# A change to a kernel

A Trainium2 kernel in raw Bass. Each change is traced through the code before it is run; then its result is given, and at the end why.

## The inputs

The reference program's inputs, by name, type and shape:

~~~text
x: float32 [3125, 128]
src: int32 [50000]
dst: int32 [50000]
edge_type_16: int32 [50000]
L0_gnn_eps: float32 [1]
L0_gnn_W1: float32 [128, 128]
L0_gnn_b1: float32 [128]
L0_gnn_W2: float32 [128, 128]
L0_gnn_b2: float32 [128]
L1_gnn_bases: float32 [8, 128, 128]
L1_gnn_coefficients: float32 [16, 8]
L1_gnn_w_self: float32 [128, 128]
~~~

## The kernel

This version passes the check below.

~~~python
import numpy as np
import concourse.bass as bass
from concourse import mybir
from contextlib import ExitStack
F32 = mybir.dt.float32
F16 = mybir.dt.float16
BF16 = mybir.dt.bfloat16
I32 = mybir.dt.int32
ALU = mybir.AluOpType
ACT = mybir.ActivationFunctionType
AX = mybir.AxisListType
N_NODES, N_EDGES, D, N_REL, N_BASES = 3125, 50000, 128, 16, 8
P = 128
TILES = 25
NP = N_NODES // TILES
DIV_MUL, DIV_SHIFT = 5243, 17
BUCKETS = -(-TILES // 2)
WIDE = 2 * NP
EC = 400
EP = N_EDGES // EC
SORTS = [(0, 0, 144, 8, 5), (0, 144, 256, 11, 4), (1, 0, 400, 4, 6)]
COLS = [cols for _, _, cols, _, _ in SORTS]
GROUP = [group for *_, group, _ in SORTS]
GROUPS = [groups for *_, groups in SORTS]
RING = [a * b for a, b in zip(GROUP, GROUPS)]
MOST = [(EP * cols + BUCKETS * (P - 1)) // P for cols in COLS]
ROUNDS = [-(-most // ring) for most, ring in zip(MOST, RING)]
CHUNKS = [rounds * ring for rounds, ring in zip(ROUNDS, RING)]
CHUNKS_BEFORE = [sum(CHUNKS[:s]) for s in range(3)]
COLS_BEFORE = [sum(COLS[:s]) for s in range(3)]
WIDEST = max(CHUNKS)
HOTS = [10, 11, 12]
assert all(ring % hots == 0 for ring, hots in zip(RING, HOTS))
GROW = [-(-group // 4) * 4 for group in GROUP]
BATCH = 8
BATCH_BUFS = 2
BESIDE_ROUNDS = [0, 4, 6]
PER_ROUND = [0] + [COLS[s] // (BATCH * BESIDE_ROUNDS[s]) // BATCH_BUFS * BATCH_BUFS for s in (1, 2)]
AHEAD = [COLS[s] // BATCH - BESIDE_ROUNDS[s] * PER_ROUND[s] for s in range(3)]
BATCHES_BEFORE = [c // BATCH for c in COLS_BEFORE]
assert all(n % BATCH_BUFS == 0 for n in PER_ROUND) and all(c % BATCH == 0 for c in COLS)
BIG = 1000.0
BANK = 512
BT = BANK // D
NBANK = -(-TILES // BT)
SPLIT = 112
EPS = 1e-5
BASES_FIRST = 6
Z_LAG = 6
def build(nc, x, src, dst, etype, eps, W1, b1, W2, b2, bases, coef, w_self, out):
    ctx = ExitStack()
    with ctx:
        def sb(name, shape, dt):
            return ctx.enter_context(nc.sbuf_tensor(name, shape, dt))
        def sem(name):
            return ctx.enter_context(nc.semaphore(name))
        h_table = nc.dram_tensor("h_table", [N_NODES, D], F32).ap()
        z_table = nc.dram_tensor("z_table", [N_NODES * N_REL, D], F32).ap()
        iota_i = sb("iota_i", [P, BANK], I32)
        pidx_i = sb("pidx_i", [P, 4], I32)
        iota_f = sb("iota_f", [P, BANK], F32)
        iota_h = sb("iota_h", [P, BANK], F16)
        iota_run = sb("iota_run", [P, P, BATCH], F16)
        pidx = sb("pidx", [P, 4], F32)
        ident = sb("ident", [P, P], F32)
        before = sb("before", [P, P], F32)
        ones = sb("ones", [P, P], F32)
        zeros_h = sb("zeros_h", [P, P], F16)
        w1_sb = sb("w1_sb", [D, D], F32)
        w2_sb = sb("w2_sb", [D, D], F32)
        ws_sb = sb("ws_sb", [D, D], F32)
        wsT = sb("wsT", [D, D], F32)
        b1_sb = sb("b1_sb", [D, 1], F32)
        b2_sb = sb("b2_sb", [NP, 1, D], F32)
        eps1 = sb("eps1", [P, 1], F32)
        coef_sb = sb("coef_sb", [P, N_REL * N_BASES], F32)
        bases_sb = sb("bases_sb", [D, N_BASES, D], F32)
        w_rel = sb("w_rel", [D, N_REL, D], F32)
        ends_i = [sb("dst_i", [EP, EC], I32), sb("src_i", [EP, EC], I32)]
        dst_i, src_i = ends_i
        type_i = sb("type_i", [EP, EC], I32)
        t0 = sb("t0", [EP, EC], I32)
        t1 = sb("t1", [EP, EC], I32)
        low_i = sb("low_i", [EP, EC], I32)
        bucket_h = sb("bucket_h", [EP, EC], F16)
        row_i = sb("row_i", [EP, EC], I32)
        scratch = sb("scratch", [P, BUCKETS * EC // 2], F32)
        member_flat = scratch[0:EP, :].bitcast(BF16)
        s0, s1, s2 = (scratch[:, i * WIDEST:(i + 1) * WIDEST].bitcast(I32) for i in range(3))
        pad_f = scratch[:, 3 * WIDEST:4 * WIDEST]
        spare = sb("spare", [P, 8736], F32)
        pos_i = sb("pos_i", [EP, EC], I32)
        chunk_f = [sb(f"chunk_f{l}", [EP, EC], F32) for l in range(2)]
        place_h = [sb(f"place_h{l}", [EP, EC], F16) for l in range(2)]
        code_a = [sb(f"code_a{l}", [EP, EC], F16) for l in range(2)]
        code_b = [sb(f"code_b{l}", [EP, EC], F32) for l in range(2)]
        count = sb("count", [EP, BUCKETS], F32)
        lower = sb("lower", [EP, BUCKETS], F32)
        adjust = sb("adjust", [EP, BUCKETS], F32)
        need_i = sb("need_i", [P, BUCKETS], I32)
        need_f = sb("need_f", [P, BUCKETS], F32)
        upto = sb("upto", [P, BUCKETS], F32)
        le_scr = sb("le_scr", [P, BUCKETS], F32)
        tile_of = sb("tile_of", [P, 4], F32)
        tile_off = [sb(f"tile_off{s}", [1, ROUNDS[s] * GROUPS[s], GROW[s]], I32) for s in range(3)]
        chunk_hot = sb("chunk_hot", [EP, BATCH_BUFS, BATCH, WIDEST], F16)
        place_hot = sb("place_hot", [EP, BATCH_BUFS, P, BATCH], F16)
        place_val_a = sb("place_val_a", [EP, BATCH_BUFS, P, BATCH], F16)
        place_val_b = sb("place_val_b", [EP, BATCH_BUFS, BATCH, P], F16)
        row_of = [sb(f"row_of{s}", [P, CHUNKS[s]], I32) for s in range(3)]
        key_of = [sb(f"key_of{s}", [P, CHUNKS[s]], F32) for s in range(3)]
        row_stage = sb("row_stage", [P, max(GROUPS), max(GROUP)], I32)
        gathered = sb("gathered", [P, max(RING), D], F32)
        node_hot = sb("node_hot", [P, max(HOTS), WIDE], F32)
        x_sb = sb("x_sb", [NP, TILES, D], F32)
        h_sb = sb("h_sb", [NP, TILES, D], F32)
        stats = sb("stats", [NP, TILES, 6], F32)
        mv = sb("mv", [NP, TILES, 2], F32)
        sd = sb("sd", [NP, TILES], F32)
        rstd = sb("rstd", [NP, TILES], F32)
        row_sum = sb("row_sum", [NP, TILES], F32)
        square_sum = sb("square_sum", [NP, TILES], F32)
        neg_mean = sb("neg_mean", [NP, TILES, 1], F32)
        rstd0 = sb("rstd0", [NP, TILES, 1], F32)
        epsc = sb("epsc", [P, 1], F32)
        w_part = gathered[:, 0:N_REL, :]
        z_stage = spare[0:NP, 0:4 * 1024].rearrange("p (s n) -> p s n", s=4)
        h2T = spare[:, 4096:4096 + TILES * NP]
        featT = spare[:, 7224:7724]
        hidT = spare[:, 7724:8224]
        y_sum = spare[0:NP, 8224:8224 + BT * D].rearrange("p (t d) -> p t d", d=D)
        ps = ctx.enter_context(nc.psum_tensor("ps", [P, 8, BANK], F32))
        psf = ps[:, :, :].rearrange("p b c -> p (b c)")
        LASTB = NBANK - 1
        USED = (TILES - BT * LASTB) * D
        pre_ps = ps[0:EP, 7, 448:448 + BUCKETS]
        tot_ps = ps[:, 7, 480:480 + BUCKETS]
        room = BANK - USED
        sort_regions = []
        for w in CHUNKS:
            parts = [(0, 0, w, ps[:, 7, 0:w]), (1, 0, min(w, room), ps[:, LASTB, USED:USED + min(w, room)])]
            if w > room:
                parts.append((1, room, w, ps[:, 7, w:w + w - room]))
            sort_regions.append(parts)
        ld_edge, ld_type, ld_x, ld_w, ld_c = sem("ld_edge"), sem("ld_type"), sem("ld_x"), sem("ld_w"), sem("ld_c")
        iota_done = sem("iota_done")
        consts_done = sem("consts_done")
        v = sem("v")
        a = sem("a")
        count_ready = sem("count_ready")
        prefix_done = sem("prefix_done")
        tileof_ready = sem("tileof_ready")
        tilerow_done = sem("tilerow_done")
        toff_ready = sem("toff_ready")
        place_ready = sem("place_ready")
        batch_ready = sem("batch_ready")
        val_ready = sem("val_ready")
        batch_used = sem("batch_used")
        sorted_read = sem("sorted_read")
        decoded = sem("decoded")
        staged = [[sem(f"staged{l}_{g}") for g in range(GROUPS[l])] for l in range(3)]
        begun = sem("begun")
        got = [[sem(f"got{l}_{g}") for g in range(GROUPS[l])] for l in range(3)]
        nhot_ready = sem("nhot_ready")
        nhot_used = sem("nhot_used")
        var_ready = sem("var_ready")
        sd_ready = sem("sd_ready")
        rstd0_ready = sem("rstd0_ready")
        centred = sem("centred")
        norm_ready = sem("norm_ready")
        h_ready = sem("h_ready")
        h_stored = sem("h_stored")
        rst_ready = sem("rst_ready")
        featT_ps = sem("featT_ps")
        featT_ready = sem("featT_ready")
        hid_ps = sem("hid_ps")
        hid_ready = sem("hid_ready")
        y_ps = sem("y_ps")
        y_used = sem("y_used")
        h2T_ps = sem("h2T_ps")
        h2T_ready = sem("h2T_ready")
        wsT_ps = sem("wsT_ps")
        wsT_ready = sem("wsT_ready")
        wrel_ready = sem("wrel_ready")
        z_ps = sem("z_ps")
        z_even, z_odd = sem("z_even"), sem("z_odd")
        z_stored = [sem(f"z_stored{s}") for s in range(4)]
        self_ps = sem("self_ps")
        self_used = sem("self_used")
        out_ready = sem("out_ready")
        out_stored = sem("out_stored")
        x_rows = x.rearrange("(p t) d -> p t d", t=TILES)
        h_rows = h_table.rearrange("(p t) d -> p t d", t=TILES)
        z_rows = z_table.rearrange("(p t r) d -> p t (r d)", t=TILES, r=N_REL)
        out_rows = out.rearrange("(p t) d -> p t d", t=TILES)
        PARTS = ((0, SPLIT), (SPLIT, NP))
        groups = [(BT * g, min(TILES, BT * (g + 1))) for g in range(NBANK)]
        def z_half(n):
            return psf[0:NP, (4 + 2 * (n % 2)) * BANK:(6 + 2 * (n % 2)) * BANK]
        def batches_ahead(engine, s, sort_batch, taken=0):
            buf = BATCHES_BEFORE[s] + taken
            turns = (AHEAD[s] - taken) // BATCH_BUFS
            if turns:
                with engine.Fori(0, turns) as r:
                    for b in range(BATCH_BUFS):
                        sort_batch(s, r * BATCH_BUFS + (taken + b), (buf + b) % BATCH_BUFS)
            for b in range(taken + turns * BATCH_BUFS, AHEAD[s]):
                sort_batch(s, b, (BATCHES_BEFORE[s] + b) % BATCH_BUFS)
        def rounds(engine, s, group_work, sort_batch):
            beside = BESIDE_ROUNDS[s + 1] if s < 2 else 0
            if beside:
                with engine.Fori(0, beside) as r:
                    for g in range(GROUPS[s]):
                        for b in range(g * PER_ROUND[s + 1] // GROUPS[s], (g + 1) * PER_ROUND[s + 1] // GROUPS[s]):
                            sort_batch(s + 1, r * PER_ROUND[s + 1] + (AHEAD[s + 1] + b),
                                       (BATCHES_BEFORE[s + 1] + AHEAD[s + 1] + b) % BATCH_BUFS)
                        group_work(s, g, r)
            if beside < ROUNDS[s]:
                with engine.Fori(beside, ROUNDS[s]) as r:
                    for g in range(GROUPS[s]):
                        group_work(s, g, r)
        block = ctx.enter_context(nc.Block())
        def stage_rows(sp, s):
            sp.wait_ge(decoded, s + 1)
            with nc.sync.Fori(0, ROUNDS[s]) as r:
                for g in range(GROUPS[s]):
                    sp.wait_ge(nhot_used, r * RING[s] + (CHUNKS_BEFORE[s] + (g + 1) * GROUP[s] + RING[0] - RING[s]))
                    sp.dma_start(row_stage[:, g, 0:GROUP[s]],
                                 row_of[s][:, bass.ds(r * RING[s] + g * GROUP[s], GROUP[s])]).then_inc(staged[s][g], 16)
        @block.sync
        def _(sp):
            for t, d in ((dst_i, dst), (src_i, src)):
                sp.dma_start(t[:, :], d.rearrange("(p c) -> p c", c=EC)).then_inc(ld_edge, 16)
            for p0, p1 in PARTS:
                sp.dma_start(x_sb[p0:p1, :, :], x_rows[p0:p1, :, :]).then_inc(ld_x, 16)
            sp.dma_start(coef_sb[:, :], coef.rearrange("(o r) b -> o (r b)", o=1).to_broadcast([P, N_REL * N_BASES])).then_inc(ld_c, 16)
            sp.dma_start(bases_sb[:, :, :], bases.rearrange("b i o -> i b o")).then_inc(ld_c, 16)
            sp.dma_start(type_i[:, :], etype.rearrange("(p c) -> p c", c=EC)).then_inc(ld_type, 16)
            sp.dma_start(w1_sb[:, :], W1).then_inc(ld_w, 16)
            sp.dma_start(w2_sb[:, :], W2).then_inc(ld_w, 16)
            sp.dma_start(ws_sb[:, :], w_self).then_inc(ld_w, 16)
            sp.dma_start(b1_sb[:, :], b1.rearrange("(p o) -> p o", o=1)).then_inc(ld_w, 16)
            sp.dma_start(b2_sb[:, 0, :], b2.rearrange("(o d) -> o d", o=1).to_broadcast([NP, D])).then_inc(ld_w, 16)
            sp.dma_start(eps1[:, :], eps.rearrange("(o d) -> o d", o=1).to_broadcast([P, 1])).then_inc(ld_w, 16)
            sp.wait_ge(h_ready, 1)
            for p0, p1 in PARTS:
                sp.dma_start(h_rows[p0:p1, :, :], h_sb[p0:p1, :, :]).then_inc(h_stored, 16)
            stage_rows(sp, 0)
            stage_rows(sp, 1)
            for t in range(TILES):
                for half in range(2):
                    slot = (2 * t + half) % 4
                    if half == 0:
                        sp.wait_ge(z_even, t + 1)
                    else:
                        sp.wait_ge(z_odd, t + 1)
                    for p0, p1 in PARTS:
                        sp.dma_start(z_rows[p0:p1, t, half * 1024:(half + 1) * 1024],
                                     z_stage[p0:p1, slot, :]).then_inc(z_stored[slot], 16)
            stage_rows(sp, 2)
            for g in range(NBANK):
                sp.wait_ge(out_ready, g + 1)
                a0, a1 = groups[g]
                for p0, p1 in PARTS:
                    sp.dma_start(out_rows[p0:p1, a0:a1, :], x_sb[p0:p1, a0:a1, :]).then_inc(out_stored, 16)
            sp.wait_ge(out_stored, 32 * NBANK)
        @block.gpsimd
        def _(pool):
            pool.iota(iota_i[:, :], [[1, BANK]], base=0, channel_multiplier=0).then_inc(iota_done, 1)
            pool.iota(pidx_i[:, :], [[P, 4]], base=0, channel_multiplier=1).then_inc(iota_done, 1)
            def add_bases(b0, b1):
                for b in range(b0, b1):
                    base = bases_sb[:, b:b + 1, :].to_broadcast([D, N_REL, D])
                    share = coef_sb[:, :].rearrange("p (r b) -> p r b", b=N_BASES)[:, :, b:b + 1].to_broadcast([D, N_REL, D])
                    pool.tensor_tensor((w_part if b else w_rel)[:, :, :], base, share, ALU.mult).then_inc(wrel_ready, 1)
                    if b:
                        pool.wait_ge(wrel_ready, 2 * b)
                        pool.tensor_tensor(w_rel[:, :, :], w_rel[:, :, :], w_part[:, :, :], ALU.add).then_inc(wrel_ready, 1)
                        pool.wait_ge(wrel_ready, 2 * b + 1)
            pool.wait_ge(ld_c, 32)
            add_bases(0, 2)
            pool.wait_ge(rstd0_ready, 1)
            pool.tensor_tensor(h_sb[:, :, :], x_sb[:, :, :], neg_mean[:, :, :].to_broadcast([NP, TILES, D]),
                               ALU.add).then_inc(centred, 1)
            pool.wait_ge(centred, 1)
            pool.tensor_tensor(h_sb[:, :, :], h_sb[:, :, :], rstd0[:, :, :].to_broadcast([NP, TILES, D]),
                               ALU.mult).then_inc(centred, 1)
            pool.wait_ge(centred, 2)
            pool.tensor_scalar(h_sb[:, :, :], h_sb[:, :, :], 0.0, None, ALU.max).then_inc(h_ready, 1)
            add_bases(2, BASES_FIRST)
            for s in range(3):
                table = h_table if s < 2 else z_table
                if s == 2:
                    pool.wait_ge(nhot_used, RING[0] + CHUNKS_BEFORE[2])
                    add_bases(BASES_FIRST, N_BASES)
                    for q in range(3):
                        pool.wait_ge(z_stored[q], 32 * ((2 * TILES - q + 3) // 4))
                with nc.gpsimd.Fori(0, ROUNDS[s]) as r:
                    for g in range(GROUPS[s]):
                        if s < 2:
                            pool.wait_ge(h_stored, 32)
                        else:
                            pool.wait_ge(z_stored[3], 32 * ((2 * TILES - 3 + 3) // 4))
                        pool.wait_ge(staged[s][g], r * 16 + 16)
                        pool.sem_inc(begun, 1)
                        for i in range(GROUP[s]):
                            pool.indirect_dma_start(
                                gathered[:, g * GROUP[s] + i, :], None, table,
                                bass.IndirectOffsetOnAxis(ap=row_stage[:, g, i:i + 1], axis=0)).then_inc(got[s][g], 16)
        @block.scalar
        def _(act):
            done = 0
            def own(ins):
                nonlocal done
                ins.then_inc(a, 1)
                done += 1
                act.wait_ge(a, done)
            act.wait_ge(consts_done, 1)
            act.wait_ge(ld_x, 32)
            for t in range(TILES):
                last = nc.scalar.activation(h_sb[:, t, :], x_sb[:, t, :], ACT.Copy, accum_out=row_sum[:, t:t + 1])
            own(last)
            own(nc.scalar.activation(neg_mean[:, :, 0], row_sum[:, :], ACT.Copy, scale=-1.0 / D))
            for t in range(TILES):
                last = nc.scalar.activation(h_sb[:, t, :], x_sb[:, t, :], ACT.Square, bias=neg_mean[:, t, :],
                                            accum_out=square_sum[:, t:t + 1])
            own(last)
            nc.scalar.activation(sd[:, :], square_sum[:, :], ACT.Sqrt, bias=epsc[0:NP, :], scale=1.0 / D).then_inc(sd_ready, 1)
            def sort_batch(s, batch, buf):
                l, c0, *_ = SORTS[s]
                act.wait_ge(place_ready, batch + (BATCHES_BEFORE[s] + 1))
                for i in range(BATCH):
                    nc.scalar.activation(place_val_b[:, buf, i, :], place_hot[:, buf, :, i], ACT.Copy,
                                         scale=code_b[l][:, bass.ds(batch * BATCH + (c0 + i), 1)]).then_inc(val_ready, 1)
            batches_ahead(nc.scalar, 0, sort_batch)
            for s in (1, 2):
                batches_ahead(nc.scalar, s, sort_batch)
                with nc.scalar.Fori(0, BESIDE_ROUNDS[s]) as r:
                    for b in range(PER_ROUND[s]):
                        sort_batch(s, r * PER_ROUND[s] + (AHEAD[s] + b), (BATCHES_BEFORE[s] + AHEAD[s] + b) % BATCH_BUFS)
            for step in range(NBANK + Z_LAG):
                g = step - 1
                if 0 <= g < NBANK:
                    act.wait_ge(hid_ps, g + 1)
                    w = (groups[g][1] - groups[g][0]) * NP
                    nc.scalar.activation(hidT[:, 0:w], ps[:, 2, 0:w], ACT.Relu, bias=b1_sb[:, :]).then_inc(hid_ready, 1)
                g = step
                if 0 <= g < NBANK:
                    act.wait_ge(featT_ps, g + 1)
                    w = (groups[g][1] - groups[g][0]) * NP
                    nc.scalar.copy(featT[:, 0:w], ps[:, g % 2, 0:w]).then_inc(featT_ready, 1)
                g = step - 3
                if 0 <= g < NBANK:
                    a0, a1 = groups[g]
                    act.wait_ge(var_ready, g + 1)
                    nc.scalar.activation(sd[:, a0:a1], mv[:, a0:a1, 1], ACT.Sqrt, bias=epsc[0:NP, :]).then_inc(sd_ready, 1)
                g = step - 4
                if 0 <= g < NBANK:
                    a0, a1 = groups[g]
                    act.wait_ge(norm_ready, g + 1)
                    nc.scalar.activation(h_sb[:, a0:a1, :], h_sb[:, a0:a1, :], ACT.Relu).then_inc(h_ready, 1)
                g = step - 5
                if 0 <= g < NBANK:
                    a0, a1 = groups[g]
                    act.wait_ge(h2T_ps, g + 1)
                    nc.scalar.copy(h2T[:, a0 * NP:a1 * NP], ps[:, g % 2, 0:(a1 - a0) * NP]).then_inc(h2T_ready, 1)
                g = step - Z_LAG
                if 0 <= g < NBANK:
                    for t in range(*groups[g]):
                        n = 2 * t + 1
                        act.wait_ge(z_ps, n + 1)
                        if n >= 4:
                            act.wait_ge(z_stored[n % 4], 32 * (n // 4))
                        nc.scalar.copy(z_stage[:, n % 4, :], z_half(n)).then_inc(z_odd, 1)
        @block.vector
        def _(dve):
            done = 0
            def own(ins):
                nonlocal done
                ins.then_inc(v, 1)
                done += 1
                dve.wait_ge(v, done)
            V = nc.vector
            dve.wait_ge(iota_done, 2)
            V.tensor_copy(iota_f[:, :], iota_i[:, :])
            V.tensor_copy(iota_h[:, :], iota_i[:, :])
            V.memset(ones[:, :], 1.0)
            V.memset(zeros_h[:, :], 0.0)
            V.memset(epsc[:, :], EPS)
            for l in range(2):
                V.memset(place_h[l][:, :], 0.0)
                V.memset(code_a[l][:, :], 0.0)
            V.tensor_copy(iota_run[:, :, :],
                          iota_i[:, 0:P].rearrange("p (v o) -> p v o", o=1).to_broadcast([P, P, BATCH]))
            own(V.tensor_copy(pidx[:, :], pidx_i[:, :]))
            V.tensor_scalar(ident[:, :], iota_f[:, 0:P], pidx[:, 0:1], None, ALU.is_equal)
            V.tensor_scalar(before[:, :], iota_f[:, 0:P], pidx[:, 0:1], None, ALU.is_gt).then_inc(consts_done, 1)
            def norm(n, a0, a1):
                dve.wait_ge(sd_ready, n + 1)
                own(V.reciprocal(rstd[:, a0:a1], sd[:, a0:a1]))
                for t in range(a0, a1):
                    last = V.tensor_scalar(h_sb[:, t, :], x_sb[:, t, :], mv[:, t, 0:1], rstd[:, t:t + 1],
                                           ALU.subtract, ALU.mult)
                last.then_inc(norm_ready, 1)
            def mean_var(a0, a1):
                for t in range(a0, a1):
                    last = V.bn_stats(stats[:, t, :], x_sb[:, t, :])
                own(last)
                for t in range(a0, a1):
                    last = V.bn_aggr(mv[:, t, :], stats[:, t, :])
                last.then_inc(var_ready, 1)
            dve.wait_ge(ld_edge, 32)
            def rank(s):
                l, c0, cols, *_ = SORTS[s]
                cs = slice(c0, c0 + cols)
                key = ends_i[l][:, cs]
                row = (src_i if l == 0 else row_i)[:, cs]
                low, scr0, scr1, spot = low_i[:, cs], t0[:, cs], t1[:, cs], pos_i[:, cs]
                member_f = member_flat[:, 0:BUCKETS * cols]
                running_f = spare[0:EP, 0:BUCKETS * cols]
                member = member_f.rearrange("p (b c) -> p b c", c=cols)
                running = running_f.rearrange("p (b c) -> p b c", c=cols)
                if l == 1:
                    dve.wait_ge(ld_type, 16)
                    own(V.scalar_tensor_tensor(row, dst_i[:, cs], float(N_REL), type_i[:, cs], ALU.mult, ALU.add))
                own(V.tensor_scalar(scr0, key, float(DIV_MUL), None, ALU.mult))
                own(V.tensor_scalar(low, scr0, DIV_SHIFT, None, ALU.logical_shift_right))
                own(V.scalar_tensor_tensor(scr0, low, -float(TILES), key, ALU.mult, ALU.add))
                V.tensor_scalar(scr1, scr0, 1, None, ALU.bitwise_and)
                own(V.tensor_scalar(scr0, scr0, 1, None, ALU.logical_shift_right))
                own(V.scalar_tensor_tensor(low, scr1, float(NP), low, ALU.mult, ALU.add))
                own(V.tensor_copy(bucket_h[:, cs], scr0))
                for b in range(BUCKETS):
                    last = V.tensor_scalar(member[:, b, :], bucket_h[:, cs], float(b), None, ALU.is_equal)
                own(last)
                own(V.tensor_tensor_scan(running_f, member_f, member_f, 0.0, ALU.add, ALU.bypass))
                V.tensor_copy(count[:, 0:1], running[:, 0, cols - 1:cols])
                V.tensor_tensor(count[:, 1:BUCKETS], running[:, 1:BUCKETS, cols - 1], running[:, 0:BUCKETS - 1, cols - 1],
                                ALU.subtract).then_inc(count_ready, 1)
                dve.wait_ge(prefix_done, s + 1)
                dve.wait_ge(count_ready, s + 1)
                V.tensor_copy(lower[:, :], pre_ps)
                own(V.tensor_scalar(need_i[:, :], tot_ps, float(P - 1), None, ALU.add))
                own(V.tensor_scalar(need_i[:, :], need_i[:, :], 7, None, ALU.logical_shift_right))
                own(V.tensor_copy(need_f[:, :], need_i[:, :]))
                own(V.tensor_tensor_scan(upto[:, :], need_f[:, :], need_f[:, :], 0.0, ALU.add, ALU.bypass))
                for q in range(4):
                    own(V.tensor_scalar(le_scr[:, :], upto[:, :], pidx[:, q:q + 1], 0.0, ALU.is_le, ALU.add,
                                        accum_out=tile_of[:, q:q + 1]))
                V.tensor_scalar(tile_of[:, :], tile_of[:, :], float(BUCKETS - 1), float(2 * D), ALU.min, ALU.mult).then_inc(tileof_ready, 1)
                own(V.tensor_tensor(need_f[:, :], upto[:, :], need_f[:, :], ALU.subtract))
                own(V.scalar_tensor_tensor(adjust[:, :], need_f[0:EP, :], float(P), lower[:, :], ALU.mult, ALU.add))
                own(V.scalar_tensor_tensor(adjust[:, :], adjust[:, :], -1.0, count[:, :], ALU.add, ALU.add))
                own(V.tensor_tensor(adjust[:, :], adjust[:, :], running[:, :, cols - 1], ALU.subtract))
                for b in range(BUCKETS):
                    last = V.scalar_tensor_tensor(running[:, b, :], running[:, b, :], adjust[:, b:b + 1], member[:, b, :],
                                                  ALU.add, ALU.mult)
                own(last)
                own(V.tensor_reduce(chunk_f[l][:, cs], running.rearrange("p b c -> p c b"), AX.X, ALU.add))
                own(V.tensor_copy(spot, chunk_f[l][:, cs]))
                V.tensor_scalar(scr0, spot, 7, None, ALU.logical_shift_right)
                own(V.tensor_scalar(scr1, spot, P - 1, None, ALU.bitwise_and))
                V.tensor_copy(chunk_f[l][:, cs], scr0)
                own(V.tensor_copy(place_h[l][:, cs], scr1))
                V.tensor_scalar(scr0, row, 8, 4, ALU.logical_shift_right, ALU.logical_shift_left)
                own(V.tensor_scalar(scr1, low, 4, None, ALU.logical_shift_right))
                own(V.scalar_tensor_tensor(scr0, scr0, 1.0, scr1, ALU.add, ALU.add))
                own(V.tensor_scalar(scr1, scr0, 2048.0, -4096.0, ALU.is_gt, ALU.mult))
                own(V.tensor_tensor(code_a[l][:, cs], scr0, scr1, ALU.add))
                V.tensor_scalar(scr0, row, 255, 4, ALU.bitwise_and, ALU.logical_shift_left)
                own(V.tensor_scalar(scr1, low, 15, None, ALU.bitwise_and))
                own(V.scalar_tensor_tensor(code_b[l][:, cs], scr0, -2048.0, scr1, ALU.add, ALU.add))
                dve.wait_ge(tilerow_done, s + 1)
                V.tensor_copy(tile_off[s][:, :, 0:GROUP[s]],
                              ps[0:1, 7, 0:CHUNKS[s]].rearrange("p (g i) -> p g i", i=GROUP[s])).then_inc(toff_ready, 1)
            def sort_batch(s, batch, buf):
                l, c0, *_ = SORTS[s]
                dve.wait_ge(batch_used, batch + (BATCHES_BEFORE[s] + 1))
                run = bass.ds(batch * BATCH + c0, BATCH)
                V.tensor_tensor(place_hot[:, buf, :, :], iota_run[0:EP, :, :],
                                place_h[l][:, run].rearrange("p (o c) -> p o c", o=1).to_broadcast([EP, P, BATCH]),
                                ALU.is_equal).then_inc(place_ready, 1)
                for i in range(BATCH):
                    V.tensor_scalar(chunk_hot[:, buf, i, 0:CHUNKS[s]], iota_h[0:EP, 0:CHUNKS[s]],
                                    chunk_f[l][:, bass.ds(batch * BATCH + (c0 + i), 1)], None, ALU.is_equal)
                dve.wait_ge(place_ready, batch + (BATCHES_BEFORE[s] + 1))
                V.tensor_tensor(place_val_a[:, buf, :, :], place_hot[:, buf, :, :],
                                code_a[l][:, run].rearrange("p (o c) -> p o c", o=1).to_broadcast([EP, P, BATCH]),
                                ALU.mult).then_inc(batch_ready, 1)
            def read_sorted(s):
                dve.wait_ge(batch_used, BATCH_BUFS + BATCHES_BEFORE[s] + COLS[s] // BATCH)
                dve.wait_ge(nhot_used, RING[0] + CHUNKS_BEFORE[s])
                w = CHUNKS[s]
                pa = ps[:, 7, 0:w]
                V.tensor_scalar(s0[:, 0:w], pa, -1.0, None, ALU.add)
                V.tensor_scalar(s2[:, 0:w], pa, 0.0, 4096.0, ALU.is_lt, ALU.mult)
                last = V.tensor_scalar(pad_f[:, 0:w], pa, 0.0, BIG, ALU.is_equal, ALU.mult)
                for k, c0, c1, where in sort_regions[s]:
                    if k == 1:
                        last = V.tensor_scalar(s1[:, c0:c1], where, 2048.0, None, ALU.add)
                last.then_inc(sorted_read, 1)
                dve.wait_ge(sorted_read, s + 1)
                if s < 2:
                    V.memset(ps[:, LASTB, USED:BANK], 0.0)
            def decode(s):
                w = CHUNKS[s]
                own(V.tensor_tensor(s0[:, 0:w], s0[:, 0:w], s2[:, 0:w], ALU.add))
                own(V.tensor_scalar(s0[:, 0:w], s0[:, 0:w], 0.0, None, ALU.max))
                own(V.tensor_scalar(s2[:, 0:w], s0[:, 0:w], 4, 8, ALU.logical_shift_right, ALU.logical_shift_left))
                own(V.tensor_scalar(row_of[s][:, :], s1[:, 0:w], 4, None, ALU.logical_shift_right))
                V.tensor_tensor(row_of[s][:, :], row_of[s][:, :], s2[:, 0:w], ALU.add).then_inc(decoded, 1)
                dve.wait_ge(decoded, s + 1)
                own(V.tensor_scalar(s0[:, 0:w], s0[:, 0:w], 15, 4, ALU.bitwise_and, ALU.logical_shift_left))
                own(V.tensor_scalar(s1[:, 0:w], s1[:, 0:w], 15, None, ALU.bitwise_and))
                own(V.tensor_tensor(pad_f[:, 0:w], pad_f[:, 0:w], s0[:, 0:w], ALU.add))
                own(V.tensor_tensor(key_of[s][:, :], pad_f[:, 0:w], s1[:, 0:w], ALU.add))
            def node_hots(s, g, r):
                for i in range(GROUP[s]):
                    k = g * GROUP[s] + i
                    dve.wait_ge(nhot_used, r * RING[s] + (CHUNKS_BEFORE[s] + k + 1 + RING[0] - HOTS[s]))
                    V.tensor_scalar(node_hot[:, k % HOTS[s], :], iota_f[:, 0:WIDE], key_of[s][:, bass.ds(r * RING[s] + k, 1)],
                                    None, ALU.is_equal).then_inc(nhot_ready, 1)
            rank(0)
            for b in range(BATCH_BUFS):
                sort_batch(0, b, b)
            dve.wait_ge(sd_ready, 1)
            V.reciprocal(rstd0[:, :, 0], sd[:, :]).then_inc(rstd0_ready, 1)
            batches_ahead(nc.vector, 0, sort_batch, BATCH_BUFS)
            for s in (1, 2):
                read_sorted(s - 1)
                decode(s - 1)
                rank(s)
                batches_ahead(nc.vector, s, sort_batch)
                rounds(nc.vector, s - 1, node_hots, sort_batch)
            dve.wait_ge(ld_w, 96)
            own(V.tensor_scalar(eps1[:, :], eps1[:, :], 1.0, None, ALU.add))
            dve.wait_ge(nhot_used, RING[0] + CHUNKS_BEFORE[2])
            for g, (a0, a1) in enumerate(groups):
                V.scalar_tensor_tensor(h_sb[:, a0:a1, :], h_sb[:, a0:a1, :], eps1[0:NP, :],
                                       psf[0:NP, a0 * D:a1 * D].rearrange("p (t d) -> p t d", d=D),
                                       ALU.mult, ALU.add).then_inc(rst_ready, 1)
            read_sorted(2)
            for step in range(NBANK + Z_LAG):
                if step == Z_LAG + 1:
                    decode(2)
                g = step - 2
                if 0 <= g < NBANK:
                    a0, a1 = groups[g]
                    y = y_sum[:, 0:a1 - a0, :]
                    dve.wait_ge(y_ps, g + 1)
                    V.tensor_tensor(y, ps[0:NP, 3, 0:(a1 - a0) * D].rearrange("p (t d) -> p t d", d=D),
                                    b2_sb[:, :, :].to_broadcast([NP, a1 - a0, D]), ALU.add).then_inc(y_used, 1)
                    dve.wait_ge(y_used, g + 1)
                    own(V.scalar_tensor_tensor(x_sb[:, a0:a1, :], y, 0.0, x_sb[:, a0:a1, :], ALU.max, ALU.add))
                    mean_var(a0, a1)
                g = step - 3
                if 0 <= g < NBANK:
                    norm(g + 1, *groups[g])
                g = step - Z_LAG
                if 0 <= g < NBANK:
                    for t in range(*groups[g]):
                        n = 2 * t
                        dve.wait_ge(z_ps, n + 1)
                        if n >= 4:
                            dve.wait_ge(z_stored[n % 4], 32 * (n // 4))
                        V.tensor_copy(z_stage[:, n % 4, :], z_half(n)).then_inc(z_even, 1)
            dve.wait_ge(wsT_ps, 1)
            V.tensor_copy(wsT[:, :], ps[:, 7, 0:D]).then_inc(wsT_ready, 1)
            for g, (a0, a1) in enumerate(groups):
                dve.wait_ge(self_ps, g + 1)
                V.tensor_tensor(x_sb[:, a0:a1, :], x_sb[:, a0:a1, :],
                                ps[0:NP, g, 0:(a1 - a0) * D].rearrange("p (t d) -> p t d", d=D), ALU.add).then_inc(self_used, 1)
            dve.wait_ge(self_used, NBANK)
            rounds(nc.vector, 2, node_hots, sort_batch)
            dve.wait_ge(nhot_used, RING[0] + sum(CHUNKS))
            for g, (a0, a1) in enumerate(groups):
                V.tensor_tensor(x_sb[:, a0:a1, :], x_sb[:, a0:a1, :],
                                psf[0:NP, a0 * D:a1 * D].rearrange("p (t d) -> p t d", d=D), ALU.add).then_inc(out_ready, 1)
        @block.tensor
        def _(pe):
            T = nc.tensor
            pe.sem_inc(nhot_used, RING[0])
            pe.sem_inc(batch_used, BATCH_BUFS)
            pe.wait_ge(consts_done, 1)
            def zero_bank(b):
                return T.matmul(ps[:, b, :], zeros_h[:, :], iota_h[:, :], start=True, stop=False, skip_group_check=True)
            def rank_sums(l):
                pe.wait_ge(count_ready, l + 1)
                T.matmul(pre_ps, before[0:EP, 0:EP], count[:, :], start=True, stop=True)
                T.matmul(tot_ps, ones[0:EP, :], count[:, :], start=True, stop=True).then_inc(prefix_done, 1)
                pe.wait_ge(tileof_ready, l + 1)
                for q in range(-(-CHUNKS[l] // P)):
                    w = min(P, CHUNKS[l] - q * P)
                    last = T.matmul(ps[0:1, 7, q * P:q * P + w], tile_of[:, q:q + 1], ident[:, 0:w], start=True, stop=True)
                last.then_inc(tilerow_done, 1)
                pe.wait_ge(toff_ready, l + 1)
            def sort_batch(s, batch, buf):
                pe.wait_ge(batch_ready, batch + (BATCHES_BEFORE[s] + 1))
                for i in range(BATCH):
                    n = batch * BATCH + (COLS_BEFORE[s] + i + 1)
                    for k, c0, c1, where in sort_regions[s]:
                        if k:
                            pe.wait_ge(val_ready, n)
                        val = place_val_b[:, buf, i, :] if k else place_val_a[:, buf, :, i]
                        last = T.matmul(where, val, chunk_hot[:, buf, i, c0:c1], start=False, stop=False,
                                        skip_group_check=True)
                last.then_inc(batch_used, 1)
            def add_up(s, g, r):
                _, offs = nc.values_load_multi_w_load_instructions(
                    tile_off[s][0:1, bass.ds(r * GROUPS[s] + g, 1), 0:GROUP[s]].rearrange("p g i -> p (g i)"),
                    engines=[mybir.EngineType.PE], min_val=0, max_val=(BUCKETS - 1) * 2 * D,
                    skip_runtime_bounds_check_because="the row is cut to the last bucket")
                pe.wait_ge(got[s][g], r * (16 * GROUP[s]) + 16 * GROUP[s])
                for i in range(GROUP[s]):
                    k = g * GROUP[s] + i
                    pe.wait_ge(nhot_ready, r * RING[s] + (CHUNKS_BEFORE[s] + k + 1))
                    for half in range(2):
                        last = T.matmul(psf[0:NP, bass.ds(offs[i] + half * D, D)],
                                        node_hot[:, k % HOTS[s], half * NP:(half + 1) * NP], gathered[:, k, :],
                                        start=False, stop=False, skip_group_check=True)
                    last.then_inc(nhot_used, 1)
            rank_sums(0)
            for b in range(8):
                zero_bank(b)
            batches_ahead(nc.tensor, 0, sort_batch)
            for s in (1, 2):
                pe.wait_ge(decoded, s)
                rank_sums(s)
                zero_bank(7)
                batches_ahead(nc.tensor, s, sort_batch)
                rounds(nc.tensor, s - 1, add_up, sort_batch)
            pe.wait_ge(wrel_ready, 2 * N_BASES - 1)
            for step in range(NBANK + Z_LAG):
                g = step
                if 0 <= g < NBANK:
                    a0, a1 = groups[g]
                    pe.wait_ge(rst_ready, g + 1)
                    if g >= Z_LAG:
                        pe.wait_ge(h2T_ready, g - 5)
                    for t in range(a0, a1):
                        last = T.transpose(ps[:, g % 2, (t - a0) * NP:(t - a0 + 1) * NP], h_sb[:, t, :], ident[0:NP, 0:NP])
                    last.then_inc(featT_ps, 1)
                g = step - 2
                if 0 <= g < NBANK:
                    a0, a1 = groups[g]
                    pe.wait_ge(hid_ready, g + 1)
                    pe.wait_ge(rst_ready, min(NBANK, g + 4))
                    if g:
                        pe.wait_ge(y_used, g)
                    for t in range(a0, a1):
                        c = (t - a0) * D
                        last = T.matmul(ps[0:NP, 3, c:c + D], hidT[:, (t - a0) * NP:(t - a0 + 1) * NP], w2_sb[:, :],
                                        start=True, stop=True)
                    last.then_inc(y_ps, 1)
                g = step - 1
                if 0 <= g < NBANK:
                    w = (groups[g][1] - groups[g][0]) * NP
                    pe.wait_ge(rst_ready, min(NBANK, g + 3))
                    pe.wait_ge(ld_w, 96)
                    pe.wait_ge(featT_ready, g + 1)
                    if g:
                        pe.wait_ge(hid_ready, g)
                    T.matmul(ps[:, 2, 0:w], w1_sb[:, :], featT[:, 0:w], start=True, stop=True).then_inc(hid_ps, 1)
                g = step - 5
                if 0 <= g < NBANK:
                    a0, a1 = groups[g]
                    pe.wait_ge(h_ready, g + 2)
                    pe.wait_ge(featT_ready, min(NBANK, step))
                    if g >= 2:
                        pe.wait_ge(h2T_ready, g - 1)
                    for t in range(a0, a1):
                        last = T.transpose(ps[:, g % 2, (t - a0) * NP:(t - a0 + 1) * NP], h_sb[:, t, :], ident[0:NP, 0:NP])
                    last.then_inc(h2T_ps, 1)
                g = step - Z_LAG
                if 0 <= g < NBANK:
                    pe.wait_ge(h2T_ready, g + 1)
                    pe.wait_ge(sorted_read, 3)
                    for t in range(*groups[g]):
                        for half in range(2):
                            if t:
                                pe.wait_ge(z_odd if half else z_even, t)
                            for q in range(2):
                                last = T.matmul(z_half(half)[:, q * BANK:(q + 1) * BANK], h2T[:, t * NP:(t + 1) * NP],
                                                w_rel[:, half * 8 + q * 4:half * 8 + q * 4 + 4, :], start=True, stop=True)
                            last.then_inc(z_ps, 1)
            pe.wait_ge(z_even, TILES)
            pe.wait_ge(z_odd, TILES)
            pe.wait_ge(ld_w, 96)
            T.transpose(ps[:, 7, 0:D], ws_sb[:, :], ident[:, :]).then_inc(wsT_ps, 1)
            pe.wait_ge(wsT_ready, 1)
            for g, (a0, a1) in enumerate(groups):
                for t in range(a0, a1):
                    last = T.matmul(ps[0:NP, g, (t - a0) * D:(t - a0 + 1) * D], h2T[:, t * NP:(t + 1) * NP], wsT[:, :],
                                    start=True, stop=True)
                last.then_inc(self_ps, 1)
            pe.wait_ge(self_used, NBANK)
            for b in range(NBANK):
                zero_bank(b)
            rounds(nc.tensor, 2, add_up, sort_batch)
_INS = ["x", "src", "dst", "edge_type_16", "L0_gnn_eps", "L0_gnn_W1", "L0_gnn_b1", "L0_gnn_W2", "L0_gnn_b2",
        "L1_gnn_bases", "L1_gnn_coefficients", "L1_gnn_w_self"]
def kernel(**inputs):
    import concourse.bacc as _bacc
    from concourse.bass_utils import run_bass_kernel_spmd as _run
    nc = _bacc.Bacc("TRN2", target_bir_lowering=False, num_devices=1)
    arrays, args = {}, []
    for name in _INS:
        a = np.ascontiguousarray(inputs[name])
        arrays[f"in_{name}"] = a
        args.append(nc.dram_tensor(f"in_{name}", a.shape, mybir.dt.from_np(a.dtype), kind="ExternalInput").ap())
    out = nc.dram_tensor("out", (N_NODES, D), F32, kind="ExternalOutput").ap()
    build(nc, *args, out)
    r = _run(nc, [arrays], core_ids=[0])
    return r.results[0]["out"]
~~~

## The check

Each version is built for the chip and then run in the instruction-level simulator with its race detector on. The run must end, and the outputs must be finite and agree with the reference within bounds. A version can fail by a data race, a semaphore race, a deadlock, NaN or inf, wrong values, a read of memory that it has not written, or a refusal by the build. The simulator fills memory that was never written with NaN and refuses most reads of bytes that still belong to an earlier tile.

## Change 1, to the kernel above

~~~diff
--- before.py
+++ after.py
@@ -34,7 +34,7 @@
 GROW = [-(-group // 4) * 4 for group in GROUP]
 BATCH = 8
 BATCH_BUFS = 2
-BESIDE_ROUNDS = [0, 4, 6]
+BESIDE_ROUNDS = [0, 3, 5]
 PER_ROUND = [0] + [COLS[s] // (BATCH * BESIDE_ROUNDS[s]) // BATCH_BUFS * BATCH_BUFS for s in (1, 2)]
 AHEAD = [COLS[s] // BATCH - BESIDE_ROUNDS[s] * PER_ROUND[s] for s in range(3)]
 BATCHES_BEFORE = [c // BATCH for c in COLS_BEFORE]
@@ -206,15 +206,16 @@
                         sort_batch(s, r * BATCH_BUFS + (taken + b), (buf + b) % BATCH_BUFS)
             for b in range(taken + turns * BATCH_BUFS, AHEAD[s]):
                 sort_batch(s, b, (BATCHES_BEFORE[s] + b) % BATCH_BUFS)
-        def rounds(engine, s, group_work, sort_batch):
-            beside = BESIDE_ROUNDS[s + 1] if s < 2 else 0
-            if beside:
-                with engine.Fori(0, beside) as r:
+        def rounds_beside(engine, s, group_work, sort_batch):
+            if BESIDE_ROUNDS[s + 1]:
+                with engine.Fori(0, BESIDE_ROUNDS[s + 1]) as r:
                     for g in range(GROUPS[s]):
                         for b in range(g * PER_ROUND[s + 1] // GROUPS[s], (g + 1) * PER_ROUND[s + 1] // GROUPS[s]):
                             sort_batch(s + 1, r * PER_ROUND[s + 1] + (AHEAD[s + 1] + b),
                                        (BATCHES_BEFORE[s + 1] + AHEAD[s + 1] + b) % BATCH_BUFS)
                         group_work(s, g, r)
+        def rounds_rest(engine, s, group_work):
+            beside = (BESIDE_ROUNDS + [0])[s + 1]
             if beside < ROUNDS[s]:
                 with engine.Fori(beside, ROUNDS[s]) as r:
                     for g in range(GROUPS[s]):
@@ -222,7 +223,12 @@
         block = ctx.enter_context(nc.Block())
         def stage_rows(sp, s):
             sp.wait_ge(decoded, s + 1)
-            with nc.sync.Fori(0, ROUNDS[s]) as r:
+            if s:
+                for g in range(GROUPS[s]):
+                    sp.wait_ge(nhot_used, CHUNKS_BEFORE[s] - RING[s - 1] + min((g + 1) * GROUP[s], RING[s - 1]) + RING[0])
+                    sp.dma_start(row_stage[:, g, 0:GROUP[s]],
+                                 row_of[s][:, g * GROUP[s]:(g + 1) * GROUP[s]]).then_inc(staged[s][g], 16)
+            with nc.sync.Fori(min(s, 1), ROUNDS[s]) as r:
                 for g in range(GROUPS[s]):
                     sp.wait_ge(nhot_used, r * RING[s] + (CHUNKS_BEFORE[s] + (g + 1) * GROUP[s] + RING[0] - RING[s]))
                     sp.dma_start(row_stage[:, g, 0:GROUP[s]],
@@ -410,14 +416,17 @@
                     last = V.bn_aggr(mv[:, t, :], stats[:, t, :])
                 last.then_inc(var_ready, 1)
             dve.wait_ge(ld_edge, 32)
-            def rank(s):
+            def rank_views(s):
                 l, c0, cols, *_ = SORTS[s]
                 cs = slice(c0, c0 + cols)
-                key = ends_i[l][:, cs]
                 row = (src_i if l == 0 else row_i)[:, cs]
-                low, scr0, scr1, spot = low_i[:, cs], t0[:, cs], t1[:, cs], pos_i[:, cs]
                 member_f = member_flat[:, 0:BUCKETS * cols]
                 running_f = spare[0:EP, 0:BUCKETS * cols]
+                return l, cs, row, low_i[:, cs], t0[:, cs], t1[:, cs], member_f, running_f
+            def rank_count(s):
+                l, cs, row, low, scr0, scr1, member_f, running_f = rank_views(s)
+                cols = COLS[s]
+                key = ends_i[l][:, cs]
                 member = member_f.rearrange("p (b c) -> p b c", c=cols)
                 running = running_f.rearrange("p (b c) -> p b c", c=cols)
                 if l == 1:
@@ -452,6 +461,14 @@
                 own(V.scalar_tensor_tensor(adjust[:, :], need_f[0:EP, :], float(P), lower[:, :], ALU.mult, ALU.add))
                 own(V.scalar_tensor_tensor(adjust[:, :], adjust[:, :], -1.0, count[:, :], ALU.add, ALU.add))
                 own(V.tensor_tensor(adjust[:, :], adjust[:, :], running[:, :, cols - 1], ALU.subtract))
+                dve.wait_ge(tilerow_done, s + 1)
+                V.tensor_copy(tile_off[s][:, :, 0:GROUP[s]],
+                              ps[0:1, 7, 0:CHUNKS[s]].rearrange("p (g i) -> p g i", i=GROUP[s])).then_inc(toff_ready, 1)
+            def rank_place(s):
+                l, cs, row, low, scr0, scr1, member_f, running_f = rank_views(s)
+                spot = pos_i[:, cs]
+                member = member_f.rearrange("p (b c) -> p b c", c=COLS[s])
+                running = running_f.rearrange("p (b c) -> p b c", c=COLS[s])
                 for b in range(BUCKETS):
                     last = V.scalar_tensor_tensor(running[:, b, :], running[:, b, :], adjust[:, b:b + 1], member[:, b, :],
                                                   ALU.add, ALU.mult)
@@ -470,9 +487,6 @@
                 V.tensor_scalar(scr0, row, 255, 4, ALU.bitwise_and, ALU.logical_shift_left)
                 own(V.tensor_scalar(scr1, low, 15, None, ALU.bitwise_and))
                 own(V.scalar_tensor_tensor(code_b[l][:, cs], scr0, -2048.0, scr1, ALU.add, ALU.add))
-                dve.wait_ge(tilerow_done, s + 1)
-                V.tensor_copy(tile_off[s][:, :, 0:GROUP[s]],
-                              ps[0:1, 7, 0:CHUNKS[s]].rearrange("p (g i) -> p g i", i=GROUP[s])).then_inc(toff_ready, 1)
             def sort_batch(s, batch, buf):
                 l, c0, *_ = SORTS[s]
                 dve.wait_ge(batch_used, batch + (BATCHES_BEFORE[s] + 1))
@@ -489,7 +503,8 @@
                                 ALU.mult).then_inc(batch_ready, 1)
             def read_sorted(s):
                 dve.wait_ge(batch_used, BATCH_BUFS + BATCHES_BEFORE[s] + COLS[s] // BATCH)
-                dve.wait_ge(nhot_used, RING[0] + CHUNKS_BEFORE[s])
+                if s:
+                    dve.wait_ge(nhot_used, RING[0] + CHUNKS_BEFORE[s - 1] + BESIDE_ROUNDS[s] * RING[s - 1])
                 w = CHUNKS[s]
                 pa = ps[:, 7, 0:w]
                 V.tensor_scalar(s0[:, 0:w], pa, -1.0, None, ALU.add)
@@ -520,18 +535,27 @@
                     dve.wait_ge(nhot_used, r * RING[s] + (CHUNKS_BEFORE[s] + k + 1 + RING[0] - HOTS[s]))
                     V.tensor_scalar(node_hot[:, k % HOTS[s], :], iota_f[:, 0:WIDE], key_of[s][:, bass.ds(r * RING[s] + k, 1)],
                                     None, ALU.is_equal).then_inc(nhot_ready, 1)
-            rank(0)
+            rank_count(0)
+            rank_place(0)
             for b in range(BATCH_BUFS):
                 sort_batch(0, b, b)
             dve.wait_ge(sd_ready, 1)
             V.reciprocal(rstd0[:, :, 0], sd[:, :]).then_inc(rstd0_ready, 1)
             batches_ahead(nc.vector, 0, sort_batch, BATCH_BUFS)
+            read_sorted(0)
+            decode(0)
+            rank_count(1)
             for s in (1, 2):
-                read_sorted(s - 1)
-                decode(s - 1)
-                rank(s)
+                rank_place(s)
                 batches_ahead(nc.vector, s, sort_batch)
-                rounds(nc.vector, s - 1, node_hots, sort_batch)
+                if s > 1:
+                    dve.wait_ge(nhot_used, RING[0] + CHUNKS_BEFORE[s - 1])
+                rounds_beside(nc.vector, s - 1, node_hots, sort_batch)
+                read_sorted(s)
+                decode(s)
+                if s < 2:
+                    rank_count(s + 1)
+                rounds_rest(nc.vector, s - 1, node_hots)
             dve.wait_ge(ld_w, 96)
             own(V.tensor_scalar(eps1[:, :], eps1[:, :], 1.0, None, ALU.add))
             dve.wait_ge(nhot_used, RING[0] + CHUNKS_BEFORE[2])
@@ -539,10 +563,7 @@
                 V.scalar_tensor_tensor(h_sb[:, a0:a1, :], h_sb[:, a0:a1, :], eps1[0:NP, :],
                                        psf[0:NP, a0 * D:a1 * D].rearrange("p (t d) -> p t d", d=D),
                                        ALU.mult, ALU.add).then_inc(rst_ready, 1)
-            read_sorted(2)
             for step in range(NBANK + Z_LAG):
-                if step == Z_LAG + 1:
-                    decode(2)
                 g = step - 2
                 if 0 <= g < NBANK:
                     a0, a1 = groups[g]
@@ -571,7 +592,7 @@
                 V.tensor_tensor(x_sb[:, a0:a1, :], x_sb[:, a0:a1, :],
                                 ps[0:NP, g, 0:(a1 - a0) * D].rearrange("p (t d) -> p t d", d=D), ALU.add).then_inc(self_used, 1)
             dve.wait_ge(self_used, NBANK)
-            rounds(nc.vector, 2, node_hots, sort_batch)
+            rounds_rest(nc.vector, 2, node_hots)
             dve.wait_ge(nhot_used, RING[0] + sum(CHUNKS))
             for g, (a0, a1) in enumerate(groups):
                 V.tensor_tensor(x_sb[:, a0:a1, :], x_sb[:, a0:a1, :],
@@ -623,12 +644,17 @@
             for b in range(8):
                 zero_bank(b)
             batches_ahead(nc.tensor, 0, sort_batch)
+            pe.wait_ge(decoded, 1)
+            rank_sums(1)
+            zero_bank(7)
             for s in (1, 2):
-                pe.wait_ge(decoded, s)
-                rank_sums(s)
-                zero_bank(7)
                 batches_ahead(nc.tensor, s, sort_batch)
-                rounds(nc.tensor, s - 1, add_up, sort_batch)
+                rounds_beside(nc.tensor, s - 1, add_up, sort_batch)
+                pe.wait_ge(decoded, s + 1)
+                if s < 2:
+                    rank_sums(s + 1)
+                    zero_bank(7)
+                rounds_rest(nc.tensor, s - 1, add_up)
             pe.wait_ge(wrel_ready, 2 * N_BASES - 1)
             for step in range(NBANK + Z_LAG):
                 g = step
@@ -674,7 +700,6 @@
                 g = step - Z_LAG
                 if 0 <= g < NBANK:
                     pe.wait_ge(h2T_ready, g + 1)
-                    pe.wait_ge(sorted_read, 3)
                     for t in range(*groups[g]):
                         for half in range(2):
                             if t:
@@ -696,7 +721,7 @@
             pe.wait_ge(self_used, NBANK)
             for b in range(NBANK):
                 zero_bank(b)
-            rounds(nc.tensor, 2, add_up, sort_batch)
+            rounds_rest(nc.tensor, 2, add_up)
 _INS = ["x", "src", "dst", "edge_type_16", "L0_gnn_eps", "L0_gnn_W1", "L0_gnn_b1", "L0_gnn_W2", "L0_gnn_b2",
         "L1_gnn_bases", "L1_gnn_coefficients", "L1_gnn_w_self"]
 def kernel(**inputs):
~~~

### Trace

1. The diff in order.
   - `BESIDE_ROUNDS` becomes [0,3,5], so `PER_ROUND` and `AHEAD` change.
   - `rounds` splits into `rounds_beside` and `rounds_rest`.
   - `stage_rows` gets an unrolled first round for s>0 with new `nhot_used` thresholds, touching `row_stage` and `staged`.
   - `rank` splits into `rank_count` and `rank_place`; the `tile_off` copy moves into the first half.
   - `read_sorted` gets a lower `nhot_used` wait (banks 6 and 7).
   - The DVE order changes: sort s is read and decoded, and sort s+1 counted, before the last round of sort s-1. A wait before `rounds_beside` is added.
   - `read_sorted(2)` and `decode(2)` move from the MLP loop to before it.
   - The PE order mirrors this. `pe.wait_ge(sorted_read, 3)` goes; `decoded, s + 1` comes.

2. Constants. RING = 40, 44, 24. MOST = 153, 262, 403, ROUNDS = 4, 6, 17, CHUNKS = 160, 264, 408, CHUNKS_BEFORE = 0, 160, 424. BATCHES_BEFORE = 0, 18, 50.
   - PER_ROUND[1] = 256//24 = 10, and 3·10 = 30 of 32 batches, AHEAD 2. PER_ROUND[2] = 400//40 = 10, 50 of 50, AHEAD 0. Both are even, so the assertion holds.
   - `batches_ahead` with AHEAD 0 gives `turns` 0 and an empty tail loop, on all three engines.
   - Buffer parity: sort 1 starts beside at 18+2 and sort 2 at 50, both even, and each trip adds 10. ACT uses the same expression, so buffers agree across engines.
   - Per-group split: 2 each over 5 groups; 2,3,2,3 over 4 groups. No batch is lost.
   - `rounds_rest(0)` runs r=3 only, `rounds_rest(1)` r=5 only, and `rounds_rest(2)` 0..16, since `(BESIDE_ROUNDS + [0])[3]` is 0.

3. Do the orders agree between PE and DVE?
   - DVE: count/place 0, sort 0, read/decode 0, count 1, place 1, 2 batches, 3 rounds beside, read/decode 1, count 2, rest 0 (r=3), place 2, 5 rounds beside, read/decode 2, rest 1.
   - PE: sums 0, sort 0, `decoded`≥1, sums 1, zero 7, 2 batches, 3 rounds, `decoded`≥2, sums 2, zero 7, rest 0, 5 rounds, `decoded`≥3, rest 1.
   - `read_sorted(1)` needs `batch_used` 2+18+32 = 52 and `nhot_used` 40+0+120 = 160; three rounds give exactly that. `read_sorted(2)` needs 102 and 40+160+220 = 420; five rounds of 44 give exactly that. No circular wait appears between them.

4. Can DVE read or memset banks 6 and 7 while PE writes them? PE's last instruction in a beside loop is an `add_up` matmul counted by `nhot_used` 160 (or 420), and the Trainium skill's TensorE page says matmuls complete in program order. After it PE sits at `pe.wait_ge(decoded, s + 1)`, raised after the reads and the memset. ACT does not touch PSUM there. `read_sorted(0)` has no `nhot_used` wait, but no `add_up` has started and PE is held at `decoded` 1.

5. Contents of bank 6. Tile 24 holds columns 0:128; the memset covers `USED:BANK`, 128:512, so the partial sums survive. The set bits remain after a DVE write, so later sort matmuls add onto 0. After sort 2 no memset follows, and rest 1 then runs over leftover data. Bucket 12 half 1 lands in columns 128:256, which are nobody's tile; the `rst_ready` reads stop at tile 24. The later z matmuls use `start=True`, and `zero_bank` reinitialises the banks before layer two's sums.

6. Bank 7 in `rank_sums(2)`. It starts after `decoded` 2, so sort 1's codes are out. DVE reads `pre_ps`/`tot_ps` before `tileof_ready`; PE writes tile rows only after that; DVE copies `tile_off` after `tilerow_done`; PE zeroes bank 7 after `toff_ready`. Moving the copy earlier releases PE earlier, and nothing in `rank_place` reads PSUM.

7. State carried from `rank_count(2)` to `rank_place(2)` across rest 0: `adjust`, `running` (spare, 13·400 = 5200 columns), `member` (scratch, 10400 bytes), `low_i`, `row_i`. Between them `node_hots(0)` writes only `node_hot`. `decode(1)` wrote scratch before `rank_count(2)`, `decode(2)` writes after `rank_place(2)`; both are DVE with `own` waits. z_stage, h2T, featT alias spare but start after `rst_ready`. `low_i` is overwritten for all 400 columns, yet sort 1's codes were already formed in `rank_place(1)`. All names used in the two halves come from `rank_views`, `cols`, `key` or `spot`.

8. Staging for sort 1. Thresholds are 160-40+min(11(g+1),40)+40 = 171, 182, 193, 200, so 131, 142, 153, 160 chunks used. Sort 0's round 3 puts chunks 120..159 in slots 0..39. Group 0 writes slots 0..10, free at 131; group 1 ends at slot 21, free at 142; group 3 reaches slots 40..43, unused by sort 0. `row_stage` rows need 128, 136, 144, 152 chunks: all met. `staged` receives 1+5 = 6 completions, matching pool's `r * 16 + 16`. `Fori(1, 6)` then has the ordinary threshold.

9. Staging for sort 2. Thresholds 424, 428, ... mean 384, 388 chunks. Is `row_stage` row 1 free at 388? Sort 1's group 1 holds chunks 391..401, so on that wait alone its gathers might still read the row. But SP reaches `stage_rows(2)` only after the store loop with `sp.wait_ge(z_even, t + 1)`, and z copies come after the DVE wait for 464 total. That closes it.

10. SP and pool progress: `stage_rows(0)` r=3, g=4 needs 160, reached by three rounds. PE's rest 0 needs only `staged[0]` gathers, so SP waiting at 171 blocks nobody. Pool's weight mixing for s=2 still waits for 464 before reusing `gathered`.

11. `node_hot` changes modulus from 10 to 11. The new wait for 40+160 before `rounds_beside(1)` drains sort 0. Before sort 2's hots the 464 wait stands. On entry, `node_hots(1)` waits at 160+1+40-11 = 190, already met.

12. The removed `sorted_read` 3 wait guarded banks 6 and 7 before z. PE now passes `decoded` 3, which follows all of `read_sorted(2)`, before any z matmul. `row_of[2]` and `key_of[2]` are written earlier into their own buffers.

13. Weighing. No fault was found. The riskiest new access is staging sort 1 into rows and gather slots while sort 0's last round is still running; `min((g + 1) * GROUP[s], RING[s - 1])` closes it with exact counts. The early read of banks 6 and 7 is closed by the 160/420 waits and the PE's `decoded` wait. The forecast is a pass, with some residue for how the builder handles the extra loops.

Verdict before the run: it passes the check (chance of passing: 89 in 100).

### Result

The version passed the check.

## Why change 1 passed

A near version failed with a data race:

~~~text
RaceCondition: Single-core race (core 0)
WRITE(gathered) without proper synchronization with prior op READ(gathered) which is PE instruction #1081, but this WRITE is only synchronized with PE instructions through #1079. The current op is SDMA packets on SWDGE queue 0 (qPoolDynamic) engines 0,1,2,3,4,5,6,7,8,9,10,11,12,13,14,15 (#167 on engine 0).
Prior Instruction I-7533 :  PE Matmult out=[dt.float32@ps_set:R[PE_tmp_7531][[4096, 125], [1, 128]]] in=[dt.float32@gathered_set+896:[[5632, 128], [1, 128]], dt.float32@node_hot_set+1875:[[3000, 128], [1, 125]]] start_tensor_calc=False stop_tensor_calc=False tile_size=(128, 128) tile_position=(0, 0)  update:S[nhot_used]++1
[cut]
~~~

From that version to this one:

~~~diff
--- before.py
+++ after.py
@@ -224,5 +224,10 @@
         def stage_rows(sp, s):
             sp.wait_ge(decoded, s + 1)
-            with nc.sync.Fori(0, ROUNDS[s]) as r:
+            if s:
+                for g in range(GROUPS[s]):
+                    sp.wait_ge(nhot_used, CHUNKS_BEFORE[s] - RING[s - 1] + min((g + 1) * GROUP[s], RING[s - 1]) + RING[0])
+                    sp.dma_start(row_stage[:, g, 0:GROUP[s]],
+                                 row_of[s][:, g * GROUP[s]:(g + 1) * GROUP[s]]).then_inc(staged[s][g], 16)
+            with nc.sync.Fori(min(s, 1), ROUNDS[s]) as r:
                 for g in range(GROUPS[s]):
                     sp.wait_ge(nhot_used, r * RING[s] + (CHUNKS_BEFORE[s] + (g + 1) * GROUP[s] + RING[0] - RING[s]))
@@ -544,4 +549,6 @@
                 rank_place(s)
                 batches_ahead(nc.vector, s, sort_batch)
+                if s > 1:
+                    dve.wait_ge(nhot_used, RING[0] + CHUNKS_BEFORE[s - 1])
                 rounds_beside(nc.vector, s - 1, node_hots, sort_batch)
                 read_sorted(s)
~~~

The riskiest place is sort 1's first round of gathers, issued while sort 0's last round is still being summed. Sort 0's round 3 puts chunks 120..159 in slots 0..39 of `gathered`. Sort 1's group 0 writes slots 0..10, so chunks through 130 must be finished: 131 chunks, or `nhot_used` 171 with the initial 40. The peeled wait gives 160 - 40 + min(11, 40) + 40 = 171.

In the near version `Fori(0, ROUNDS[s])` used the ordinary formula at r = 0: 160 + 11 + 40 - 44 = 167, which is 127 chunks, ending at slot 6. That formula steps back by the new ring of 44, though the previous ring was 40. The message fits: `gathered_set+896` is slot 7 (896/128), and `node_hot_set+1875` is slot 7, second half. PE #1081 is therefore chunk 127's second matmul, and #1079 is chunk 126's, the last one covered.

The original kernel kept the same formula safe because `decoded` 2 followed a `read_sorted(1)` that waited for `nhot_used` 200, all of sort 0. The change lowers that wait to 160, so for `gathered` the staging wait must carry the order alone. The second hunk does the same for `node_hot`: the first `node_hots(1)` waits at 160 + 1 + 40 - 11 = 190, which is 150 chunks, while slot 0 still belongs to chunk 150; the added wait for 200 closes that.

The rule, from the code and the message, is that a slot may be rewritten only after its last matmul is counted.

On a chip. No chip run of this version is shown, and a pass in the simulator leaves that open.

The trace in hindsight. The forecast was right. Step 8 decided it, with 171, 182, 193, 200 and the 131-chunk need for slots 0..10; it matches the near version's message. The pass settles the residue in step 13 about the builder and the extra loops.

Two false steps. Step 1 says that `read_sorted(2)` moves out of the MLP loop; it stood just before that loop, and only `decode(2)` was inside, but nothing later rests on this. The other is in step 10, "needs only `staged[0]` gathers". `add_up` also executes `pe.wait_ge(nhot_ready, ...)`, so rest 0 needs DVE's `node_hots` too. DVE reaches them after `rank_count(2)` without any wait on sort 1's staging, so the conclusion of no deadlock stands. The remaining counts agree when recomputed.

To carry over. When a slot ring's size changes between phases and a change lets the phases overlap, recompute the first round's reuse threshold from the previous ring's layout, and check whether a removed or lowered wait had been hiding a wrong one.
